# A change to a kernel

A Trainium2 kernel in raw Bass. Each change is traced through the code before it is run; then its result is given, and at the end why.

## The inputs

From the reference program:

~~~python
kernel_name = 'mk_gnn_preln_d4_gnn_r16_56ef97'
~~~

The reference program's inputs, by name, type and shape:

~~~text
x: float32 [3125, 128]
src: int32 [100000]
dst: int32 [100000]
edge_weight: float32 [100000]
L0_gnn_W_msg: float32 [2, 256, 256]
L0_gnn_b_msg: float32 [2, 256]
L0_gnn_W_ih: float32 [2, 384, 256]
L0_gnn_W_hh: float32 [2, 384, 128]
L0_gnn_b_ih: float32 [2, 384]
L0_gnn_b_hh: float32 [2, 384]
L1_gnn_W: float32 [128, 128]
L1_gnn_b: float32 [128]
L2_gnn_W_src: float32 [128, 128]
L2_gnn_b_src: float32 [128]
L2_gnn_W_dst: float32 [128, 128]
L2_gnn_b_dst: float32 [128]
L2_gnn_W_v: float32 [128, 128]
L2_gnn_b_v: float32 [128]
L3_gnn_W1: float32 [128, 128]
L3_gnn_b1: float32 [128]
L3_gnn_W_self: float32 [128, 128]
L3_gnn_W_neigh: float32 [128, 128]
L3_gnn_b_sage: float32 [128]
L3_gnn_W2: float32 [128, 128]
L3_gnn_b2: float32 [128]
~~~

## The kernel

This version passes the check below. Parts that the changes do not touch are left out, as marked.

~~~python
import concourse.bass as bass
from concourse import mybir
from contextlib import ExitStack
N = 3125
E = 100000
P = 128
F = 128
NBR = -(-N // P)
NB = 28
NG = NB // 4
TAIL = N - (NBR - 1) * P
TILE = 128
CT = 4
CE = CT * TILE
# ... lines 15 to 17 left out
EB = 7
TR = EB * P
FULL = E // TILE
REST = E - FULL * TILE
# ... lines 22 to 24 left out
WIN = 256
NT = -(-E // TILE)
NW = NT // 2
NCH = 7
CW = 512
MC = NCH * CW
X0 = N
PADC = MC - 1
ORDER = [6, 0, 1, 2, 3, 4, 5]
FIRST = [0, 1, 2, 3, 4, 5, 6]
AEV = [2, 1, 3, 4, 5, 6, 7]
GRP = [(b, min(4, NBR - b)) for b in range(0, NBR, 4)]
NQ = NCH * len(GRP)
NTL = NCH * NBR
# ... lines 39 to 49 stand in the diff
    ctx = ExitStack()
    with ctx:
        def sb(name, shape, dt=f32):
            return ctx.enter_context(nc.sbuf_tensor(name, shape, dt))
        def sem(name):
            return ctx.enter_context(nc.semaphore(name))
        def dram(name, shape, dt=f32):
            return nc.dram_tensor(name, shape, dt).ap()
        cut_d = dram("cut_d", (TR * TILE,), bf16)
        wsum_d = dram("wsum_d", (TR * TILE, 1))
        adj_d = dram("adj_d", (ADJ + NT * TILE, 2))
        cnt_d = dram("cnt_d", (NCH, P, NBR, CW), bf16)
        row_d = dram("row_d", (3, 2, TR * TILE), bf16)
        tab_sv = dram("tab_sv", (NBR * P, 2 * F))
        tab_d = dram("tab_d", (NBR * P, F))
        seg_d = dram("seg_d", (TR * TILE,), bf16)
        run_d = dram("run_d", (NC * CE + NB * P, F))
        run_z = run_d.rearrange("(p k e) f -> p k (e f)", p=P, e=7)
        frac_d = dram("frac_d", (NC * CE, 2 * F))
        X = sb("X", [P, NBR, F])
# ... lines 70 to 72 left out
        V = sb("V", [P, NB, F])
        HTx = sb("HTx", [P, NB * P + 1])
        HT = HTx[:, 0:NB * P]
# ... lines 76 to 86 left out
        bq = sb("bq", [96, 3 * P])
        bq3 = sb("bq3", [96, 3 * P], bf16)
        ident = sb("ident", [P, P])
        ones = sb("ones", [P, P])
        dst_i, src_i, w_t, dst_f = (VT[:, k * TR:(k + 1) * TR].rearrange("p (b e) -> p b e", e=TILE) for k in range(4))
        dst_i, src_i = dst_i.bitcast(i32), src_i.bitcast(i32)
        src_e = sb("src_e", [P, TR])
        head_e = sb("head_e", [P, TR])
        prev_i = sb("prev_i", [P, EB], i32)
        prev_f = sb("prev_f", [P, EB])
        zero = sb("zero", [P, TILE], bf16)
        masks = sb("masks", [P, 3, EB, TILE], bf16)
        keep_t, cut_t, seg_t = (masks[:, k, :, :] for k in range(3))
        onesb = sb("onesb", [P, TILE], bf16)
        identb = sb("identb", [P, P], bf16)
        nident = sb("nident", [P, P])
        tfirst_i = sb("tfirst_i", [P, EB], i32)
# ... lines 104 to 120 left out
        tails = HTx[0:1, 0:2 * TR].rearrange("p (u t) -> p u t", u=2)
        carry = HTx[0:1, 2 * TR:3 * TR + 1]
        cprev = sb("cprev", [P, EB])
# ... lines 124 to 131 left out
        G = sb("G", [P, R, CT, 2 * F])
        mring = sb("mring", [P, R, CE], bf16)
        ST = sb("ST", [P, 2, CE])
        OSF = sb("OSF", [P, 2, CT, 2 * F])
        OS = OSF[:, :, :, 0:F]
        RB = sb("RB", [P, 2 * CE + 1])
# ... lines 138 to 140 left out
        DN = HT[:, 0:2 * CE].rearrange("p (s e) -> p s e", s=2)
        sring = HT[:, 2 * CE:4 * CE].bitcast(bf16).rearrange("p (s e) -> p s e", s=R)
        M2 = sb("M2", [P, 2, 2, 512])
        Ee, NV = M2[:, 0, :, :], M2[:, 1, :, :]
        big = G[:, :, :, :].rearrange("p a b c -> p (a b c)")
# ... lines 146 to 151 left out
        EV = big[:, 0:2 * 4 * 256].rearrange("p (s k c) -> p s k c", s=2, c=256)
        TF = M2[:, :, :, :].rearrange("p a b c -> p (a b c)")[:, 0:EB * F].rearrange("p (b f) -> p b f", f=F)
        vf = V[:, :, :].rearrange("p b c -> p (b c)")
        P_t = V[:, 0:EB, :]
        lead = V[:, EB:2 * EB, :]
        head_t = V[:, 2 * EB:3 * EB, :]
        S_t = V[:, 3 * EB:4 * EB, :]
        m2 = M2[:, :, :, :].rearrange("p a b c -> p (a b c)")
        src_f, first_t = (m2[:, k * TR:(k + 1) * TR].rearrange("p (b e) -> p b e", e=TILE) for k in range(2))
        src_n = src_e[:, :].bitcast(i32)
# ... lines 162 to 168 stand in the diff
        adj = big[:, 0:4 * 2 * CW].rearrange("p (s c u) -> p s c u", s=4, u=2)
        resid = big[:, 0:NBR * F].rearrange("p (b f) -> p b f", f=F)
        onehot = m2.bitcast(bf16).rearrange("p (s k c) -> p s k c", s=2, c=CW)
        degb = big[:, 0:NBR * P]
        dst_t, prev_t, col_t, tmp_t, sel = vf[:, 0:784], vf[:, 784:784 + 785], vf[:, 1570:1570 + 784], vf[:, 2356:2356 + 784], vf[:, 3140:3140 + P]
        pay = D01[:, :, :].rearrange("p a b -> p (a b)")[:, 0:4 * NW].rearrange("p (w k u) -> p w k u", k=2, u=2)
        mk = masks[:, :, :, :].rearrange("p a b c -> p (a b c)")
        xsp = mk[:, 0:3 * CW].rearrange("p (m k f) -> p m k f", m=3, f=F)
        xdr = mk[:, 3 * CW:4 * CW].rearrange("p (k f) -> p k f", f=F)
        xcol_i = ST[:, :, :].rearrange("p a b -> p (a b)")[:, 0:784].bitcast(i32)
        rb = RB[:, :]
        xcols, xdeg = rb[:, 0:CW], rb[:, CW:2 * CW]
        osf = OSF[:, :, :, :].rearrange("p a b c -> p (a b c)").bitcast(bf16)
        ring = [osf[:, 0:2048], osf[:, 2048:4096], ST[:, :, :].rearrange("p a b -> p (a b)").bitcast(bf16),
                mring[:, :, :].rearrange("p a b -> p (a b)")]
        PS = ctx.enter_context(nc.psum_tensor("PS", [P, 8, 512], f32))
# ... lines 185 to 201 left out
        rowt = sem("rowt")
        rowsd = sem("rowsd")
        rowst = sem("rowst")
        rld = [sem(f"rld{k}") for k in range(4)]
        eqd = sem("eqd")
        prod = sem("prod")
        wrl = sem("wrl")
        summed = sem("summed")
# ... lines 210 to 231 left out
        nstep = sem("nstep")
        tr = sem("tr")
# ... lines 234 to 275 left out
        runz = sem("runz")
        bqz = sem("bqz")
        bqld = sem("bqld")
        bqd = sem("bqd")
        hdld = sem("hdld")
        prep2 = sem("prep2")
        keyed = sem("keyed")
# ... lines 283 to 305 left out
        def _(sp):
            sp.wait_ge(cleared, 4)
            for tile, name in ((src_i, "src"), (dst_i, "dst"), (w_t, "edge_weight")):
                nfull = FULL // P
                sp.dma_start(tile[:, 0:nfull, :], a[name][0:nfull * P * TILE].rearrange("(b p e) -> p b e", p=P, e=TILE)).then_inc(eld, 16)
                sp.dma_start(tile[0:FULL - nfull * P, nfull, :], a[name][nfull * P * TILE:FULL * TILE].rearrange("(p e) -> p e", e=TILE)).then_inc(eld, 16)
                sp.dma_start(tile[FULL - nfull * P:FULL - nfull * P + 1, nfull, 0:REST], a[name][FULL * TILE:E].rearrange("(o e) -> o e", o=1)).then_inc(eld, 16)
            whole = E // TR
            sp.dma_start(w_row[0:whole, :], a["edge_weight"][0:whole * TR].rearrange("(p e) -> p e", e=TR)).then_inc(wrl, 16)
            sp.dma_start(w_row[whole:whole + 1, 0:E - whole * TR], a["edge_weight"][whole * TR:E].rearrange("(o e) -> o e", o=1)).then_inc(wrl, 16)
            def fill(j):
                sp.dma_start(adj_d[j * SZ:(j + 1) * SZ, :].rearrange("(p k c) u -> p k (c u)", p=P, c=CW),
                             rb[:, 0:2 * CW].unsqueeze(1).to_broadcast([P, NBR, 2 * CW])).then_inc(fsem[j], 16)
            sp.wait_ge(zeroed, 1)
            fill(ORDER[0])
            for k, j in enumerate(ORDER):
                if k + 1 < NCH:
                    fill(ORDER[k + 1])
                if k + 2 == NCH:
                    ends = a["dst"][0:(NW - 1) * WIN].rearrange("(w e) -> w e", e=WIN)
                    for i, (p0, w0, n) in enumerate(((1, 0, 127), (0, 127, 128), (0, 255, 128), (0, 383, NW - 1 - 383))):
                        sp.dma_start(hd_i[p0:p0 + n, i:i + 1], ends[w0:w0 + n, WIN - 1:WIN], allow_slow_non_contiguous=True).then_inc(hdld, 16)
                    ends = a["dst"][0:FULL * TILE].rearrange("(t e) -> t e", e=TILE)
                    sp.dma_start(prev_i[1:P, 0:1], ends[0:P - 1, TILE - 1:TILE], allow_slow_non_contiguous=True).then_inc(prevld, 16)
                    sp.dma_start(prev_i[:, 1:EB - 1], ends[P - 1:(EB - 1) * P - 1, TILE - 1:TILE].rearrange("(b p) o -> p (b o)", p=P), allow_slow_non_contiguous=True).then_inc(prevld, 16)
# ... lines 331 to 344 stand in the diff
            def cnt_load(q):
                j, (b0, nb) = ORDER[q // len(GRP)], GRP[q % len(GRP)]
                sp.dma_start(ring[q % 4][:, 0:nb * CW].rearrange("p (b c) -> p b c", c=CW), cnt_d[j, :, b0:b0 + nb, :]).then_inc(cld[q % 4], 16)
            def cnt_store(q):
                j, (b0, nb) = FIRST[q // len(GRP)], GRP[q % len(GRP)]
                sp.wait_ge(cvt, (q // len(GRP)) * NBR + b0 + nb)
                sp.dma_start(cnt_d[j, :, b0:b0 + nb, :], ring[q % 4][:, 0:nb * CW].rearrange("p (b c) -> p b c", c=CW)).then_inc(cnst[q % 4], 16)
            def unzip_pass():
                sp.wait_ge(summed, NP)
# ... lines 354 to 379 left out
            def att_pass():
                sp.wait_ge(segst, 16)
                def load(h, c):
                    at = bass.ds(c * CE, CE)
                    sp.dma_start(GZ[:, h, :, :], run_d[at, :].rearrange("(k e) f -> e k f", e=TILE)).then_inc(gld[h], 16)
                    sp.dma_start(mring[:, h, :], cut_d[at].partition_broadcast(P)).then_inc(gld[h], 16)
                    sp.dma_start(sring[:, h, :], seg_d[at].partition_broadcast(P)).then_inc(gld[h], 16)
                def store(q, c):
                    sp.wait_ge(ev, c + 1)
                    sp.dma_start(frac_d[bass.ds(c * CE, CE), :].rearrange("(k e) f -> e k f", e=TILE), OSF[:, q, :, :]).then_inc(odma[q], 16)
# ... lines 390 to 414 left out
            sp.wait_ge(tfg, 16 * EB)
            at_tiles = run_d[0:NC * CE, :].rearrange("(t e) f -> t (e f)", e=TILE)[:, 0:F]
# ... lines 417 to 425 left out
            sp.dma_start(out[0:(NBR - 1) * P, :].rearrange("(j p) f -> p j f", p=P), X[:, 0:NBR - 1, :]).then_inc(zsem, 16)
            sp.dma_start(out[(NBR - 1) * P:N, :], X[0:TAIL, NBR - 1, :]).then_inc(zsem, 16)
            sp.wait_ge(zsem, 32)
        @block.gpsimd
        def _(pool):
            pool.memset(ident[:, :], 0.0).then_inc(cst, 1)
# ... lines 432 to 448 left out
            pool.affine_select(out=ident[:, :], in_=ident[:, :], compare_op=ALU.not_equal, fill=1.0, base=0,
# ... lines 450 to 452 left out
            def scatter():
                def issue(k, g, w):
                    pool.indirect_dma_start(adj_d, bass.IndirectOffsetOnAxis(ap=place[:, 2 * w + k:2 * w + k + 1], axis=0), pay[:, w, k, :], None).then_inc(sgr[k][g % 2], 16)
                def landed(k, g):
                    pool.wait_ge(sgr[k][g % 2], 16 * GW * (g // 2 + 1))
                pool.wait_ge(gated, 1)
                for g in range(NSG + 1):
                    if g < NSG:
# ... lines 461 to 468 stand in the diff
                        for w in range((g - 1) * GW, g * GW):
                            issue(1, g - 1, w)
                    if g >= 2:
                        landed(1, g - 2)
                        pool.sem_inc(gdn, 1)
                landed(1, NSG - 1)
                pool.sem_inc(gdn, 1)
            def last_sums():
# ... lines 477 to 480 left out
            def att_pass():
# ... lines 482 to 486 left out
                for b in range(EB):
# ... lines 488 to 501 left out
            pool.wait_ge(runz, 64)
# ... lines 503 to 508 left out
        def _(pe):
            def turn4(bank, blocks):
                for k, b in enumerate(blocks):
                    last = nc.tensor.transpose(PS[:, bank, k * P:(k + 1) * P], b, ident[:, :])
# ... lines 513 to 524 left out
            pe.wait_ge(eld, 16 * 9)
            for n, (tab, ready, b0) in enumerate(((src_f, srcd, 0), (w_t, srcd, 2), (dst_f, dstd, 4))):
                pe.wait_ge(ready, 1)
                for b in range(EB):
                    last = nc.tensor.transpose(PS[:, b0 + b // 4, (b % 4) * P:(b % 4 + 1) * P], tab[:, b, :], ident[:, :])
                last.then_inc(pst, 1)
            pe.wait_ge(cst2, 4)
            pe.wait_ge(prep2, 1)
            nc.tensor.matmul(PS[:, 6, 0:512], sel, dst_t[:, 0:512], start=True, stop=True)
            nc.tensor.matmul(PS[:, 7, 0:272], sel, dst_t[:, 512:784], start=True, stop=True).then_inc(pst, 1)
            pe.wait_ge(prep2, 2)
# ... lines 536 to 553 stand in the diff
                if n >= 2:
                    pe.wait_ge(tre, n - 1)
                turn4(4 + n % 2, [WN[:, b, :] for b in range(4 * g, min(4 * g + 4, NWB))]).then_inc(tr, 1)
                state["tr"] += 1
            pe.wait_ge(tre, state["tr"])
            for t in range(2):
                ih = WT[:, t * 13 + 4:t * 13 + 10, :].rearrange("p (q m) c -> p q m c", m=2)
                if t:
                    pe.wait_ge(cg, t)
                for half in range(2):
                    for m in range(2):
                        last = nc.tensor.matmul(PS[:, 6 + half, 0:384], WN[:, t * 13 + 2 * m + half, :], ih[:, :, m, :], start=m == 0, stop=m == 1)
                for m in range(2):
# ... lines 567 to 572 stand in the diff
                    last = nc.tensor.matmul(PS[0:1, 6 - 2 * u + b // 4, (b % 4) * P:(b % 4 + 1) * P], t[:, b, P - 1:P], ident[:, :], start=True, stop=True)
            last.then_inc(pst, 1)
            pe.wait_ge(carryd, 1)
            for b in range(EB):
                last = nc.tensor.matmul(PS[:, 6, b:b + 1], carry[0:1, b * P:(b + 1) * P], ones[0:1, 0:1], start=True, stop=True)
            last.then_inc(pst, 1)
            pe.wait_ge(segm, 1)
            for b in range(EB):
# ... lines 581 to 589 stand in the diff
                pe.wait_ge(tre, state["tr"])
                for ci in range(NCH):
                    s = ci % 2
                    if ci >= 2:
                        pe.wait_ge(aev0, ci - 1)
                    for b in range(NBR):
                        q = ci * len(GRP) + b // 4
                        pe.wait_ge(cvt, ci * NBR + b + 1)
                        rhs = ring[q % 4][:, (b % 4) * CW:(b % 4 + 1) * CW]
                        for k, h in enumerate((split1, split2, split3)):
                            nc.tensor.matmul(PS[:, s, :], h[:, b, :], rhs, start=b == 0 and k == 0, stop=b == NBR - 1 and k == 2, skip_group_check=True)
                        last = nc.tensor.matmul(PS[:, 2 + s, :], onesb[:, :], rhs, start=b == 0, stop=b == NBR - 1, skip_group_check=True)
# ... lines 602 to 627 left out
            def dense_pass(d, tile, after):
                f = {"n": 0}
                def fold(bank, w):
# ... lines 631 to 634 left out
                    for k in range(4):
                        for m in range(3):
                            last = nc.tensor.matmul(PS[:, bank, 0:w], xsp[:, m, k, :], onehot[:, s, k, 0:w], start=False, stop=k == 3 and m == 2, skip_group_check=True)
                    last.then_inc(acc, 1)
                for ci, j in enumerate(ORDER):
                    bank = 6 if ci == 0 else 4 + ci % 2
                    if ci >= 3:
                        pe.wait_ge(aev, NCH * (d - 1) + AEV[ci - 2])
                    for b in range(NBR):
                        tile(ci, b, PS[:, bank, :])
# ... lines 645 to 647 left out
                    else:
                        fold(bank, CW)
# ... lines 650 to 654 left out
            def counts(d, take):
                def tile(ci, b, o):
# ... lines 657 to 659 left out
                    rhs = ring[q % 4][:, (b % 4) * CW:(b % 4 + 1) * CW]
                    for k, h in enumerate((split1, split2, split3)):
# ... lines 662 to 670 left out
            def att_pass():
                pe.wait_ge(cst2, 2)
                def front(i, h, c, young):
# ... lines 674 to 678 left out
                    for k in range(CT):
                        o = PS[:, q, k * P:(k + 1) * P]
                        nc.tensor.matmul(o, G[:, h, k, 0:F], ident[:, :], is_transpose=True, start=k == 0, stop=False, skip_group_check=True)
                        last = nc.tensor.matmul(o, GZ[:, h, k, :], HM[:, q, k * P:(k + 1) * P], start=False, stop=False, skip_group_check=True)
                    last.then_inc(ga, 1)
                def lift(q, c):
                    pe.wait_ge(ge, c + 1)
                    nc.tensor.matmul(PS[:, q, :], ident[:, :], Ee[:, q, :], start=False, stop=True, skip_group_check=True).then_inc(leaky, 1)
# ... lines 687 to 697 left out
                def body(i, first, final):
                    for h in range(R):
# ... lines 700 to 707 left out
                        nc.tensor.matmul(PS[:, 4 + q, :], ident[:, :], RB[:, q * CE:(q + 1) * CE], start=True, stop=False)
# ... lines 709 to 726 left out
            for r in range(2):
# ... lines 728 to 732 left out
                def gates(g):
# ... lines 734 to 738 left out
                    for k in range(KB(g)):
                        n = slice(g * 512 + k * P, g * 512 + (k + 1) * P)
                        nc.tensor.matmul(PS[:, k, :], bmul[:, n], bgate[:, r, :], start=True, stop=False)
                        nc.tensor.matmul(PS[:, k, 0:256], HT[:, n], hh[:, 0:2, :], start=False, stop=False)
                        nc.tensor.matmul(PS[:, k, 384:512], HT[:, n], hh[:, 2, :], start=False, stop=False)
# ... lines 744 to 768 left out
            def xw(g):
                for k in range(KB(g)):
                    last = nc.tensor.matmul(PS[:, 6 + g % 2, k * P:(k + 1) * P], HT[:, g * 512 + k * P:g * 512 + (k + 1) * P], WD[:, 0, :], start=True, stop=True)
# ... lines 772 to 780 left out
            pe.wait_ge(bqd, 1)
            def qkv(g):
                for k in range(KB(g)):
                    o = PS[:, 4 * (g % 2) + k, 0:384]
                    nc.tensor.matmul(o, HT[:, g * 512 + k * P:g * 512 + (k + 1) * P], WT[:, 26:29, :], start=True, stop=False)
                    last = nc.tensor.matmul(o, onesb[0:96, :], bq3[:, :], start=False, stop=True)
# ... lines 787 to 793 left out
            product(lambda g: nc.tensor.matmul(PS[:, 6 + g % 2, 0:KB(g) * P], WD[:, 1, :], HT[:, g * 512:g * 512 + KB(g) * P], start=True, stop=True))
# ... lines 795 to 798 left out
            def scale(g):
# ... lines 800 to 802 left out
                for k in range(KB(g)):
                    b = 4 * g + k
                    last = nc.tensor.matmul(PS[:, n % 2, k * P:(k + 1) * P], invdeg[:, b:b + 1].to_broadcast([P, P]), ident[:, :], start=True, stop=True)
# ... lines 806 to 809 left out
            def hidden(g):
                n = slice(g * 512, g * 512 + KB(g) * P)
# ... lines 812 to 815 left out
            def last_product(g):
                for k in range(KB(g)):
                    nc.tensor.matmul(PS[:, 6 + g % 2, k * P:(k + 1) * P], HT[:, g * 512 + k * P:g * 512 + (k + 1) * P], WD[:, 4, :], start=True, stop=False)
# ... lines 819 to 822 left out
        def _(act):
# ... lines 824 to 836 left out
            def take_agg(d, cols, raw, after):
                raw()
                nc.scalar.activation(xcols[:, 0:NW], PS[:, 6, X0 - 6 * CW:X0 - 6 * CW + NW], ACT.Copy).then_inc(xev, 1)
                for n, ci in enumerate([1, 0, 2, 3, 4, 5, 6]):
                    j, bank = ORDER[ci], 6 if ci == 0 else 4 + ci % 2
                    act.wait_ge(acc, NCH * (d - 1) + n + 1)
                    nc.scalar.activation(cols[:, j * CW:j * CW + KB(j) * P], PS[:, bank, 0:KB(j) * P], ACT.Copy).then_inc(aev, 1)
# ... lines 844 to 888 left out
            for k, n in enumerate(("src", "v", "dst")):
                act.dma_start(WN[:, 26 + k, :], a[f"L2_gnn_W_{n}"]).then_inc(ldw, 16)
            for k, n in enumerate(("L1_gnn_W", "L3_gnn_W1", "L3_gnn_W_self", "L3_gnn_W_neigh", "L3_gnn_W2")):
# ... lines 892 to 898 left out
            for k, n in enumerate(("src", "v", "dst")):
                for m in range(3):
                    act.dma_start(bq[32 * m:32 * m + 1, k * P:(k + 1) * P], a[f"L2_gnn_b_{n}"].rearrange("(o f) -> o f", o=1)).then_inc(bqld, 16)
            act.wait_ge(cleared, 8)
            for t in range(2):
                act.dma_start(bgate[1:2, t, 0:384], a["L0_gnn_b_ih"][t:t + 1, :]).then_inc(ldb, 16)
                act.dma_start(bgate[2:3, t, 0:256], a["L0_gnn_b_hh"][t:t + 1, 0:256]).then_inc(ldb, 16)
                act.dma_start(bgate[2:3, t, 384:512], a["L0_gnn_b_hh"][t:t + 1, 256:384]).then_inc(ldb, 16)
            act.dma_start(X[:, 0:NBR - 1, :], a["x"][0:(NBR - 1) * P, :].rearrange("(j p) f -> p j f", p=P)).then_inc(xld, 16)
# ... lines 908 to 926 stand in the diff
                act.wait_ge(pwt, t + 1)
# ... lines 928 to 935 stand in the diff
                    s = ci % 2
                    act.wait_ge(gdone, (ci + 1) * len(GRP))
                    if ci == NCH - 1:
                        nc.scalar.activation(xcols[:, 0:NW], PS[:, s, X0 - 6 * CW:X0 - 6 * CW + NW], ACT.Copy)
                        nc.scalar.activation(xdeg[:, 0:NW], PS[:, 2 + s, X0 - 6 * CW:X0 - 6 * CW + NW], ACT.Copy).then_inc(xev, 1)
                    n = slice(j * CW, j * CW + KB(j) * P)
                    nc.scalar.activation(AT[:, n], PS[:, s, 0:KB(j) * P], ACT.Copy)
                    real = min(KB(j) * P, N - j * CW)
                    nc.scalar.activation(VT[:, j * CW:j * CW + real], PS[:, 2 + s, 0:real], ACT.Copy).then_inc(aev0, 1)
                for j in range(NCH):
                    act.wait_ge(fadd, j + 1)
                    n = slice(j * CW, j * CW + KB(j) * P)
                    nc.scalar.activation(bmul[0:1, n], degb[0:1, n], ACT.Copy).then_inc(dgr, 1)
            for r in range(2):
                if r:
                    take(groups(HT))
                def gates(g):
# ... lines 953 to 956 left out
                    n = slice(0, KB(g))
# ... lines 958 to 970 left out
            take(groups(HT))
# ... lines 972 to 981 left out
            take(groups(HT))
            for g in range(NG):
# ... lines 984 to 987 left out
                b0 = 4 * (g % 2)
                nc.scalar.activation(EV[:, g % 2, 0:n, :], PS[:, b0:b0 + n, 0:256], ACT.Copy)
                nc.scalar.activation(V[:, 4 * g:4 * g + n, :], PS[:, b0:b0 + n, 256:384], ACT.Copy).then_inc(mev, 1)
# ... lines 991 to 993 left out
            take(groups(HT))
# ... lines 995 to 1000 left out
            for g in range(NG):
                act.wait_ge(mm, state["mm"] + 1)
                nc.scalar.activation(groups(HT)[g], PS[:, 6 + g % 2, 0:KB(g) * P], ACT.Relu, bias=bcol[:, 1:2]).then_inc(mev, 1)
# ... lines 1004 to 1009 left out
        def _(dve):
            chain = {"n": 0}
            def step(ins):
                chain["n"] += 1
                ins.then_inc(nstep, 1)
                dve.wait_ge(nstep, chain["n"])
# ... lines 1016 to 1024 left out
            v.memset(X[:, NBR - 1:NBR, :], 0.0).then_inc(cleared, 4)
            v.memset(bq[:, :], 0.0).then_inc(bqz, 1)
            v.memset(bmul[:, :], 1.0)
            v.memset(onesb[:, :], 1.0)
# ... lines 1029 to 1041 left out
            pv = PS[:, :, :].rearrange("p b c -> p (b c)")
            v.tensor_copy(dst_t, pv[:, 2048:2048 + 784]).then_inc(prep2, 1)
            step(v.tensor_copy(src_e[:, :], pv[:, 0:TR]))
            step(v.tensor_tensor(col_t, col_t, dst_t, ALU.subtract))
            def parts(k, x):
                step(v.tensor_copy(pieces[:, 0, k, :], x))
                step(v.tensor_tensor(rest, x, pieces[:, 0, k, :], ALU.subtract))
                step(v.tensor_copy(pieces[:, 1, k, :], rest))
                return v.tensor_tensor(pieces[:, 2, k, :], rest, pieces[:, 1, k, :], ALU.subtract)
            dve.wait_ge(pst, 4)
            step(v.tensor_copy(prev_t[:, 1:785], pv[:, 3072:3072 + 784]))
            pairs = lambda t: t.rearrange("p (w k) -> p w k", k=2)
            step(v.tensor_tensor(pairs(tmp_t), pairs(dst_t), pairs(prev_t[:, 0:784])[:, :, 0:1].to_broadcast([P, 392, 2]), ALU.is_equal))
            step(v.tensor_tensor(col_t, col_t, tmp_t, ALU.mult))
            step(v.tensor_tensor(col_t, col_t, dst_t, ALU.add))
            step(v.tensor_scalar(col_t, col_t, float(PADC), None, ALU.min))
            step(v.tensor_copy(tmp_t.bitcast(i32), col_t))
            step(v.tensor_scalar(tmp_t.bitcast(i32), tmp_t.bitcast(i32), 9, None, ALU.logical_shift_right))
            step(v.tensor_copy(tmp_t, tmp_t.bitcast(i32)))
            step(v.scalar_tensor_tensor(col_t, tmp_t, float((NBR * P - 1) * CW), col_t, ALU.mult, ALU.add))
            v.memset(off_f[:, NT:TR], 0.0)
            step(v.scalar_tensor_tensor(off_f[:, 0:NT], src_e[:, 0:NT], float(CW), col_t[:, 0:NT], ALU.mult, ALU.add))
            dve.sem_inc(prep2, 1)
            step(v.tensor_copy(place[:, :], off_f[:, 0:NT]))
            dve.wait_ge(wrl, 32)
            step(parts(1, w_row))
            dve.wait_ge(rowt, 1)
            parts(0, pv[:, 2048:2048 + TR]).then_inc(rowsd, 1)
            firsts = dst_t[0:1, 0:2 * GW * NSG].rearrange("p (g t) -> p g t", t=2 * GW)[:, :, 0]
            lasts_t = prev_t[0:1, 1:1 + 2 * GW * NSG].rearrange("p (g t) -> p g t", t=2 * GW)[:, :, 2 * GW - 1]
            step(v.tensor_copy(gate_i[:, 0:NSG], lasts_t))
            step(v.tensor_scalar(gate_i[:, 0:NSG], gate_i[:, 0:NSG], 9, None, ALU.logical_shift_right))
            step(v.tensor_copy(gate_f[:, 0:NSG], gate_i[:, 0:NSG]))
            step(v.tensor_scalar(gate_f[:, 0:NSG], gate_f[:, 0:NSG], 2.0, float(NCH), ALU.add, ALU.min))
            step(v.tensor_copy(gate_i[:, 0:NSG], gate_f[:, 0:NSG]))
            for j in range(6):
# ... lines 1078 to 1083 stand in the diff
                x, c, h = X[:, 0:NBR, :], A[:, 0:NBR, :], H[:, 0:NBR, :]
                step(v.tensor_reduce(mean[:, 0:NBR], x, AX.X, ALU.add))
                step(v.tensor_scalar(mean[:, 0:NBR], mean[:, 0:NBR], 1.0 / F, None, ALU.mult))
                step(v.tensor_tensor(c, x, bc(mean), ALU.subtract))
                step(v.tensor_tensor(h, c, c, ALU.mult))
                step(v.tensor_reduce(tmpn[:, 0:NBR], h, AX.X, ALU.add))
                v.tensor_scalar(tmpn[:, 0:NBR], tmpn[:, 0:NBR], 1.0 / F, EPS, ALU.mult, ALU.add).then_inc(lnv, 1)
# ... lines 1091 to 1128 stand in the diff
            step(v.tensor_tensor(keep_t[:, :, 0], dst_f[:, :, 0], prev_f[:, :], ALU.is_equal))
            v.tensor_scalar(cut_t, keep_t, BIG, -BIG, ALU.mult, ALU.add).then_inc(cutd, 1)
            for b in range(EB):
                v.tensor_tensor_scan(P_t[:, b, :], keep_t[:, b, :], w_t[:, b, :], 0.0, ALU.mult, ALU.add)
                last = v.tensor_tensor_scan(lead[:, b, :], keep_t[:, b, :], zero[:, :], 1.0, ALU.mult, ALU.add)
            last.then_inc(tailsd, 1)
            step(v.tensor_scalar(prev_f[:, :], dst_f[:, :, 0], float(NBR * P - 1), None, ALU.min))
            step(v.tensor_copy(tfirst_i[:, :], prev_f[:, :]))
            step(v.tensor_scalar(src_f, keep_t, -1.0, 1.0, ALU.mult, ALU.add))
            step(v.memset(src_f[:, :, 0], 0.0))
            for b in range(EB):
                step(v.tensor_tensor_scan(first_t[:, b, :], onesb[:, :], src_f[:, b, :], 0.0, ALU.mult, ALU.add))
            step(v.tensor_copy(seg_t, first_t))
            step(v.memset(src_f[:, :, 0], 1.0))
            step(v.scalar_tensor_tensor(head_t, first_t, 1.0, src_f, ALU.add, ALU.mult))
            v.tensor_scalar(head_t, head_t, -1.0, None, ALU.add).then_inc(segm, 1)
            dve.wait_ge(pst, 5)
            v.memset(carry[:, 0:1], 0.0)
            v.tensor_copy(tails[:, 0, :], pv[0:1, 3072:3072 + TR])
            step(v.tensor_copy(tails[:, 1, :], pv[0:1, 2048:2048 + TR]))
            v.tensor_tensor_scan(carry[:, 1:TR + 1], tails[:, 1, :], tails[:, 0, :], 0.0, ALU.mult, ALU.add).then_inc(carryd, 1)
            dve.wait_ge(pst, 6)
            step(v.tensor_copy(cprev[:, :], PS[:, 6, 0:EB]))
            for b in range(EB):
                last = v.scalar_tensor_tensor(S_t[:, b, :], lead[:, b, :], cprev[:, b:b + 1], P_t[:, b, :], ALU.mult, ALU.add)
            last.then_inc(wsumd, 1)
            dve.wait_ge(hdld, 64)
            step(v.tensor_copy(hd[:, :], hd_i[:, :]))
            for j in range(NCH):
                v.tensor_scalar(hdj[:, j, :], hd[:, :], float(-j * CW), None, ALU.add)
# ... lines 1159 to 1172 stand in the diff
            v.memset(VT[:, N:NBR * P], 0.0)
            def gathered():
                for g in range(NG):
                    dve.wait_ge(agg[g], 16 * KB(g))
            def split(h, scratch):
                step(v.tensor_copy(split1, h))
                step(v.tensor_tensor(scratch, h, split1, ALU.subtract))
                step(v.tensor_copy(split2, scratch))
                step(v.tensor_tensor(split3[:, :, :], scratch, split2, ALU.subtract))
                dve.sem_inc(hsr, 1)
            def hots(s, j):
                for k in range(4):
                    last = v.tensor_scalar(onehot[:, s, k, :], iota_c[:, :], hdj[:, j, k:k + 1], None, ALU.is_equal)
                last.then_inc(ohd, 1)
            def split_extras(d, bank):
                dve.wait_ge(xtr, d + 1)
                x = [xsp[:, m, :, :].rearrange("p k f -> p (k f)") for m in range(3)]
                step(v.tensor_copy(x[0], PS[:, bank, :]))
                step(v.tensor_tensor(xcols, PS[:, bank, :], x[0], ALU.subtract))
                step(v.tensor_copy(x[1], xcols))
                v.tensor_tensor(x[2], xcols, x[1], ALU.subtract).then_inc(xrd, 1)
            def first_pass():
# ... lines 1195 to 1199 left out
                for n in range(NCH + 1):
# ... lines 1201 to 1204 left out
                    if n >= 1:
                        j, s = n - 1, (n - 1) % 2
                        c = slice(j * CW, j * CW + KB(j) * P)
                        dve.wait_ge(fold0, j + 1)
                        dve.wait_ge(aev0, j + 1)
                        v.tensor_tensor(AT[:, c], AT[:, c], PS[:, 4 + s, 0:KB(j) * P], ALU.add)
                        step(v.tensor_tensor(degb[:, c], VT[:, c], PS[:, 6 + s, 0:KB(j) * P], ALU.add))
                        v.tensor_tensor(VT[:, c], degb[:, c], HT[:, c], ALU.mult).then_inc(fadd, 1)
# ... lines 1213 to 1215 left out
                dve.sem_inc(degd, 1)
            def places():
                dve.wait_ge(pfx, 1)
                r_ = slice(0, NBR)
                step(v.tensor_copy(cum[:, r_], PS[:, 7, 32:32 + NBR]))
                step(v.tensor_tensor_scan(offs[:, r_], ones[:, r_], cum[:, r_], 0.0, ALU.mult, ALU.add))
                step(v.tensor_tensor(offs[:, r_], offs[:, r_], cum[:, r_], ALU.subtract))
                step(v.tensor_tensor(cum[:, r_], offs[:, r_], PS[:, 7, 0:NBR], ALU.add))
                step(v.tensor_tensor(trow[:, r_], cum[:, r_], deg[:, r_], ALU.add))
                step(v.tensor_scalar(trow[:, r_], trow[:, r_], -1.0, 0.0, ALU.add, ALU.max))
                v.tensor_copy(last_i[:, r_], trow[:, r_]).then_inc(lasts, 1)
                dve.wait_ge(lasts, 1)
                step(v.tensor_scalar(trow[:, r_], nval[:, r_], float(NC * CE), None, ALU.add))
                step(v.tensor_tensor(cum[:, r_], cum[:, r_], trow[:, r_], ALU.subtract))
                step(v.tensor_tensor(cum[:, r_], cum[:, r_], has[:, r_], ALU.mult))
                step(v.tensor_tensor(cum[:, r_], cum[:, r_], trow[:, r_], ALU.add))
# ... lines 1232 to 1234 left out
                step(v.tensor_tensor(invdeg[:, :], invdeg[:, :], has[:, :], ALU.mult))
            def dense_pass(d, after):
# ... lines 1237 to 1242 left out
                for ci, j in enumerate(ORDER):
# ... lines 1244 to 1252 left out
            def unzip(ci):
                for b in range(NBR):
# ... lines 1255 to 1260 left out
                    v.tensor_copy(ring[q % 4][:, (b % 4) * CW:(b % 4 + 1) * CW], pairs[:, :, 3]).then_inc(cvt, 1)
            def att_pass():
# ... lines 1263 to 1265 left out
                dve.sem_inc(gstaged, 1)
# ... lines 1267 to 1270 left out
                def heads(i, h, c):
                    dve.wait_ge(gld[h], 48 * i + 48)
                    v.tensor_tensor(HM[:, h % 2, :].rearrange("p (k e) -> p k e", e=TILE),
                                    sring[:, h, :].rearrange("p (k e) -> p k e", e=TILE),
                                    head_e[:, bass.ds(c * CT, CT)].unsqueeze(2).to_broadcast([P, CT, TILE]),
                                    ALU.is_equal).then_inc(hm, 1)
                def weighted(h, c):
# ... lines 1278 to 1280 left out
                    v.tensor_tensor(NV[:, q, :], D01[:, q, CE:2 * CE], PS[:, 6 + q, :], ALU.mult).then_inc(gback, 1)
                def denominator(h, c, young, chunk0):
# ... lines 1283 to 1287 left out
                    v.tensor_tensor_scan(DN[:, q, :], PS[:, 4 + q, :], D01[:, q, CE:2 * CE], DN[:, 1 - q, CE - 1:CE], ALU.mult, ALU.add).then_inc(gback, 1)
                def numerator(h, c):
                    q = h % 2
                    dve.wait_ge(gback, GB * c + 1)
                    v.tensor_tensor_scan(ST[:, q, :], PS[:, 4 + q, :], NV[:, q, :], ST[:, 1 - q, CE - 1:CE], ALU.mult, ALU.add).then_inc(gback, 1)
                def body(i, first, final):
                    for h in range(R):
# ... lines 1295 to 1303 left out
                        v.tensor_tensor_scan(RB[:, e0 + 1:e0 + CE + 1], mring[:, h, :], PS[:, q, :], RB[:, e0:e0 + 1], ALU.add, ALU.max).then_inc(gfront, 1)
# ... lines 1305 to 1316 left out
                    body(i, False, False)
                body(IT - 1, False, True)
                weighted((NC - 1) % R, NC - 1)
                denominator((NC - 1) % R, NC - 1, False, False)
                numerator((NC - 1) % R, NC - 1)
            st = {"gr": 0, "inv": 0}
            dve.wait_ge(h_ready, 1)
            dve.wait_ge(maskst, 16)
# ... lines 1325 to 1331 stand in the diff
                    split(H[:, 0:NBR, :], V[:, 0:NBR, :])
                    dve.wait_ge(tre, TRE_R1)
                    v.tensor_tensor(VT[:, 0:NBR * P], degb, HT[:, 0:NBR * P], ALU.mult).then_inc(vtd, 1)
                def gates(g):
                    n = st["gr"]
                    kk = slice(4 * g, 4 * g + KB(g))
                    dve.wait_ge(gact, 2 * n + 1)
                    cd = cand.rearrange("p (k c) -> p k c", c=P)[:, 0:KB(g), :]
                    tn = tnh.rearrange("p (k c) -> p k c", c=P)[:, 0:KB(g), :]
                    oz = omz.rearrange("p (k c) -> p k c", c=P)[:, 0:KB(g), :]
                    step(v.tensor_tensor(cd, rgate.rearrange("p (k c) -> p k c", c=P)[:, 0:KB(g), :], PS[:, 0:KB(g), 384:512], ALU.mult))
                    v.tensor_tensor(cd, cd, PS[:, 0:KB(g), 256:384], ALU.add).then_inc(gdve, 1)
                    dve.wait_ge(gact, 2 * n + 2)
                    step(v.tensor_tensor(tn, tn, H[:, kk, :], ALU.subtract))
                    step(v.tensor_tensor(tn, tn, oz, ALU.mult))
                    step(v.tensor_tensor(tn, tn, has[:, kk].unsqueeze(2).to_broadcast([P, KB(g), F]), ALU.mult))
                    v.tensor_tensor(H[:, kk, :], H[:, kk, :], tn, ALU.add).then_inc(gdve, 1)
                    st["gr"] += 1
                if r == 0:
# ... lines 1351 to 1354 left out
                    dve.sem_inc(h_ready, 1)
# ... lines 1356 to 1360 left out
            step(v.tensor_tensor(wlast[:, :], wlast[:, :], has[:, :], ALU.mult))
            step(v.tensor_scalar(wlast[:, :], wlast[:, :], 1.0, None, ALU.add))
# ... lines 1363 to 1366 left out
            step(v.tensor_tensor(dis[:, :], dis[:, :], wlast[:, :], ALU.mult))
            step(v.tensor_tensor(X[:, 0:NBR, :], X[:, 0:NBR, :], H[:, 0:NBR, :], ALU.add))
# ... lines 1369 to 1372 left out
            r_ = slice(0, NBR)
            step(v.tensor_tensor(A[:, r_, :], A[:, r_, :], V[:, r_, :], ALU.add))
            step(v.tensor_tensor(A[:, r_, :], A[:, r_, :], bc(dis), ALU.mult))
            step(v.tensor_tensor(A[:, r_, :], A[:, r_, :], b1bc[:, :].unsqueeze(1).to_broadcast([P, NBR, F]), ALU.add))
            step(v.tensor_tensor(X[:, r_, :], X[:, r_, :], A[:, r_, :], ALU.add))
# ... lines 1378 to 1382 left out
            step(v.tensor_tensor(A[:, r_, :], A[:, r_, :], H[:, r_, :], ALU.mult))
            step(v.tensor_tensor(A[:, r_, :], A[:, r_, :], bc(has), ALU.mult))
            step(v.tensor_tensor(X[:, r_, :], X[:, r_, :], A[:, r_, :], ALU.add))
# ... lines 1386 to 1389 left out
            def scale(g):
# ... lines 1391 to 1393 left out
                c = slice(g * 512, g * 512 + KB(g) * P)
                v.tensor_tensor(AT[:, c], AT[:, c], PS[:, n % 2, 0:KB(g) * P], ALU.mult).then_inc(scl, 1)
# ... lines 1396 to 1398 left out
            v.tensor_tensor(X[:, r_, :], X[:, r_, :], H[:, r_, :], ALU.add).then_inc(osem, 1)
# ... lines 1400 to 1424 left out
~~~

## The check

Each version is built for the chip and then run in the instruction-level simulator with its race detector on. The run must end, and the outputs must be finite and agree with the reference within bounds. A version can fail by a data race, a semaphore race, a deadlock, NaN or inf, wrong values, a read of memory that it has not written, or a refusal by the build. The simulator fills memory that was never written with NaN and refuses most reads of bytes that still belong to an earlier tile.

## Change 1, to the kernel above

~~~diff
--- before.py
+++ after.py
@@ -39,11 +39,8 @@
 ADJ = NBR * P * MC
 GW = 17
 NSG = NW // GW
-NP = -(-NW // 2)
-PA = 128
+NP = -(-NW // 4)
 PC = 512
-KBANK = [0, 1, 4, 5]
-WBANK = [2, 3, 6, 7]
 def build(nc, a, out):
     f32, bf16, i32 = mybir.dt.float32, mybir.dt.bfloat16, mybir.dt.int32
     ALU, ACT, AX = mybir.AluOpType, mybir.ActivationFunctionType, mybir.AxisListType
@@ -162,7 +159,7 @@
         halves = AH[:, :, :].bitcast(bf16)
         split1, split2 = halves[:, :, 0:F], halves[:, :, F:2 * F]
         off_f = big[:, 0:TR]
-        sums = [big[:, TR:TR + 4 * PC], M2[:, :, :, :].rearrange("p a b c -> p (a b c)"), HT[:, 0:4 * PC]]
+        sums = [big[:, TR:TR + 6 * PC], vf[:, 0:6 * PC], HT[:, 0:6 * PC]]
         pieces = HT[:, 0:3 * TR].bitcast(bf16).rearrange("p (m k c) -> p m k c", m=3, k=2)
         rest = HT[:, 3 * TR:4 * TR]
         w_row = mring[:, :, :].rearrange("p a b -> p (a b)").bitcast(f32)[:, 0:TR]
@@ -331,14 +328,14 @@
                     sp.dma_start(prev_i[0:FULL - (EB - 1) * P + 1, EB - 1:EB], ends[(EB - 1) * P - 1:FULL, TILE - 1:TILE], allow_slow_non_contiguous=True).then_inc(prevld, 16)
                 sp.wait_ge(fsem[j], 16)
                 sp.sem_inc(filled, 1)
+            for k in range(4):
+                sp.dma_start(run_z[:, k * 29:(k + 1) * 29, :], rb[:, 0:896].unsqueeze(1).to_broadcast([P, 29, 896])).then_inc(runz, 16)
             sp.wait_ge(cutd, 1)
             sp.dma_start(cut_d.rearrange("(b p e) -> p b e", p=P, e=TILE), cut_t).then_inc(maskst, 16)
             sp.wait_ge(segm, 1)
             sp.dma_start(seg_d.rearrange("(b p e) -> p b e", p=P, e=TILE), seg_t).then_inc(segst, 16)
             sp.wait_ge(wsumd, 1)
             sp.dma_start(wsum_d.rearrange("(b p e) o -> p b (e o)", p=P, e=TILE), S_t).then_inc(wsumst, 16)
-            for k in range(4):
-                sp.dma_start(run_z[:, k * 29:(k + 1) * 29, :], rb[:, 0:896].unsqueeze(1).to_broadcast([P, 29, 896])).then_inc(runz, 16)
             def adj_load(order, n):
                 j, b = order[n // NBR], n % NBR
                 sp.dma_start(adj[:, n % 4, :, :], adj_v[j, b * P:(b + 1) * P, :, :]).then_inc(tld[n % 4], 16)
@@ -461,8 +458,8 @@
                         pool.wait_ge(filled, pool.value_load(gate_i[0:1, g:g + 1], min_val=1, max_val=NCH))
                         pool.sem_inc(opened, 1)
                         for w in range(g * GW, (g + 1) * GW):
-                            if w % 2 == 0 or w == g * GW:
-                                pool.wait_ge(summed, w // 2 + 1)
+                            if w % 4 == 0 or w == g * GW:
+                                pool.wait_ge(summed, w // 4 + 1)
                             issue(0, g, w)
                     if g >= 1:
                         landed(0, g - 1)
@@ -536,18 +533,16 @@
             for b in range(EB):
                 last = nc.tensor.transpose(PS[:, 4 + b // 4, (b % 4) * P:(b % 4 + 1) * P], off_f[:, b:b + (P - 1) * EB + 1:EB], ident[:, :])
             last.then_inc(rowt, 1)
-            def merge(start, stop):
-                for j in range(start, stop):
-                    g, s = j // 2, j % 2
-                    if s == 0:
-                        pe.wait_ge(rld[g % 4], 16 * (g // 4 + 1))
-                    if j >= 4:
-                        pe.wait_ge(prod, j - 3)
-                    for k, bank in enumerate((KBANK[j % 4], WBANK[j % 4])):
-                        last = nc.tensor.matmul(PS[:, bank, :], onesb[0:3, :], ring[g % 4][0:3, (2 * k + s) * PC:(2 * k + s + 1) * PC], start=True, stop=True)
+            def merge():
+                for j in range(NP):
+                    b0 = 4 * (j % 2)
+                    pe.wait_ge(rld[j % 4], 16 * (j // 4 + 1))
+                    if j >= 2:
+                        pe.wait_ge(prod, j - 1)
+                    for k in range(2):
+                        for s in range(2):
+                            last = nc.tensor.matmul(PS[:, b0 + 2 * k + s, :], onesb[0:3, :], ring[j % 4][0:3, (2 * k + s) * PC:(2 * k + s + 1) * PC], start=True, stop=True)
                     last.then_inc(keyed, 1)
-            merge(0, PA)
-            pe.wait_ge(prod, PA)
             pe.wait_ge(ldw, 16 * 20)
             for g in range(8):
                 n = state["tr"]
@@ -567,6 +562,8 @@
                     last = nc.tensor.matmul(PS[0:1, 4, 0:384], bmcol[:, t, m:m + 1], ih[:, :, m, :], start=m == 0, stop=m == 1)
                 last.then_inc(pwt, 1)
             pe.wait_ge(cg, 2)
+            merge()
+            pe.wait_ge(prod, NP)
             pe.wait_ge(tailsd, 1)
             for u, t in enumerate((P_t, lead)):
                 for b in range(EB):
@@ -581,9 +578,7 @@
                 last = nc.tensor.transpose(PS[:, 4 + b // 4, (b % 4) * P:(b % 4 + 1) * P], head_t[:, b, :], ident[:, :])
             last.then_inc(pst, 1)
             pe.wait_ge(h_ready, 1)
-            merge(PA, NP)
             pe.wait_ge(hsr, 1)
-            pe.wait_ge(prod, NP)
             turn_nodes(lambda b: H[:, b, :])
             def first_pass():
                 pe.wait_ge(summed, NP)
@@ -908,19 +903,14 @@
             act.dma_start(X[0:TAIL, NBR - 1, :], a["x"][(NBR - 1) * P:N, :]).then_inc(xld, 16)
             def row_load(g):
                 act.dma_start(ring[g % 4][0:3, :].rearrange("m (k c) -> m k c", k=2), row_d[:, :, g * 2 * PC:(g + 1) * 2 * PC]).then_inc(rld[g % 4], 16)
-            def merge(start, stop):
-                for g in range(start // 2, stop // 2):
-                    if g + 4 < -(-NP // 2):
-                        act.wait_ge(keyed, 2 * g + 2)
-                        row_load(g + 4)
+            def merge():
+                for g in range(NP - 4):
+                    act.wait_ge(keyed, g + 1)
+                    row_load(g + 4)
             act.wait_ge(rowsd, 1)
             for m in range(3):
                 for k in range(2):
                     act.dma_start(row_d[m, k, :].rearrange("(p c) -> p c", p=P), pieces[:, m, k, :]).then_inc(rowst, 16)
-            act.wait_ge(rowst, 96)
-            for g in range(4):
-                row_load(g)
-            merge(0, PA)
             take([wt[:, g * 512:min((g + 1) * 512, NWB * P)] for g in range(8)])
             act.wait_ge(ldb, 96)
             for t in range(2):
@@ -928,8 +918,11 @@
                 for half in range(2):
                     nc.scalar.activation(US[:, t, half, :], PS[:, 6 + half, 0:384], ACT.Copy)
                 nc.scalar.activation(bgate[0:1, t, 0:384], PS[0:1, 4, 0:384], ACT.Copy).then_inc(cg, 1)
+            act.wait_ge(rowst, 96)
+            for g in range(4):
+                row_load(g)
+            merge()
             ln_sqrt(1)
-            merge(PA, NP)
             take(groups(HT))
             def first_pass():
                 for ci, j in enumerate(FIRST):
@@ -1078,6 +1071,14 @@
                 step(v.tensor_scalar(gate_f[:, 0:NSG], firsts, float((j + 1) * CW), 0.0, ALU.is_lt, ALU.add, accum_out=gate_f[:, NSG + j:NSG + j + 1]))
             step(v.tensor_scalar(gate_f[:, NSG:NSG + 6], gate_f[:, NSG:NSG + 6], 1.0, None, ALU.max))
             v.tensor_copy(gate_i[:, NSG:NSG + 6], gate_f[:, NSG:NSG + 6]).then_inc(gated, 1)
+            dve.wait_ge(bqld, 16 * 9)
+            step(v.tensor_copy(bq3[:, :], bq[:, :]))
+            for m in range(2):
+                for p in range(32 * (m + 1), 96, 32):
+                    r = slice(p, p + 32)
+                    step(v.tensor_tensor(bq[r, :], bq[r, :], bq3[r, :], ALU.subtract))
+                    step(v.tensor_copy(bq3[r, :], bq[r, :]))
+            dve.sem_inc(bqd, 1)
             def bc(t):
                 return t[:, 0:NBR].unsqueeze(2).to_broadcast([P, NBR, F])
             def layernorm(n):
@@ -1091,38 +1092,42 @@
                 dve.wait_ge(lns, n)
                 step(v.reciprocal(rstd[:, 0:NBR], rstd[:, 0:NBR]))
                 v.scalar_tensor_tensor(h, c, 0.0, bc(rstd), ALU.max, ALU.mult).then_inc(h_ready, 1)
-            def merge(start, stop):
+            def merge():
                 def shaped(j):
-                    n = min(2 * j + 2, NW) - 2 * j
-                    T = sums[j % 3].rearrange("p (u x) -> p u x", u=2)[:, :, 0:n * PC]
-                    return n, T, T.rearrange("p u (w k e) -> p u w k e", w=n, k=2)
-                def rows(bank, n):
-                    return PS[:, bank, 0:n * WIN].rearrange("p (w e) -> p w e", w=n).unsqueeze(2).to_broadcast([P, n, 2, WIN])
+                    n = min(4 * j + 4, NW) - 4 * j
+                    T = sums[j % 3].rearrange("p (u x) -> p u x", u=2)
+                    return n, T[:, :, 0:n * TILE].rearrange("p u (w e) -> p u w e", e=TILE), T[:, :, n * TILE:3 * n * TILE].rearrange("p u (w e) -> p u w e", e=WIN)
+                def rows(j, k, n):
+                    return PS[:, 4 * (j % 2) + 2 * k:4 * (j % 2) + 2 * k + 2, :].rearrange("p b c -> p (b c)")[:, 0:n * WIN].rearrange("p (w e) -> p w e", e=WIN)
                 def equal(j):
-                    n, _, T = shaped(j)
-                    keys = off_f[:, 4 * j:4 * j + 2 * n].rearrange("p (w k) -> p w k", k=2).unsqueeze(3).to_broadcast([P, n, 2, WIN])
+                    n, T0, T1 = shaped(j)
+                    keys = off_f[:, 8 * j:8 * j + 2 * n].rearrange("p (w k) -> p w k", k=2).unsqueeze(3)
                     dve.wait_ge(keyed, j + 1)
                     if j >= 3:
                         dve.wait_ge(summed, j - 2)
-                    v.tensor_tensor(T[:, 1, :, :, :], rows(KBANK[j % 4], n), keys, ALU.is_equal).then_inc(eqd, 1)
+                    v.tensor_tensor(T0[:, 1, :, :], rows(j, 0, n)[:, :, 0:TILE], keys[:, :, 0, :].to_broadcast([P, n, TILE]), ALU.is_equal)
+                    v.tensor_tensor(T1[:, 1, :, :], rows(j, 0, n), keys[:, :, 1, :].to_broadcast([P, n, WIN]), ALU.is_equal).then_inc(eqd, 1)
                 def product(j):
-                    n, _, T = shaped(j)
+                    n, T0, T1 = shaped(j)
                     dve.wait_ge(eqd, j + 1)
-                    v.tensor_tensor(T[:, 0, :, :, :], T[:, 1, :, :, :], rows(WBANK[j % 4], n), ALU.mult).then_inc(prod, 1)
+                    v.tensor_tensor(T0[:, 0, :, :], T0[:, 1, :, :], rows(j, 1, n)[:, :, 0:TILE], ALU.mult)
+                    v.tensor_tensor(T1[:, 0, :, :], T1[:, 1, :, :], rows(j, 1, n), ALU.mult).then_inc(prod, 1)
                 def total(j):
-                    n, T, _ = shaped(j)
+                    n, T0, T1 = shaped(j)
                     dve.wait_ge(prod, j + 1)
-                    v.tensor_reduce(pay[:, 2 * j:2 * j + n, :, :].rearrange("p w k u -> p u (w k)"), T.rearrange("p u (x e) -> p u x e", e=WIN), AX.X, ALU.add).then_inc(summed, 1)
-                equal(start)
-                equal(start + 1)
-                for j in range(start, stop):
-                    if j > start:
+                    s = pay[:, 4 * j:4 * j + n, :, :].rearrange("p w k u -> p k u w")
+                    v.tensor_reduce(s[:, 0, :, :], T0, AX.X, ALU.add)
+                    v.tensor_reduce(s[:, 1, :, :], T1, AX.X, ALU.add).then_inc(summed, 1)
+                equal(0)
+                equal(1)
+                for j in range(NP):
+                    if j >= 1:
                         total(j - 1)
                     product(j)
-                    if j + 2 < stop:
+                    if j + 2 < NP:
                         equal(j + 2)
-                total(stop - 1)
-            merge(0, PA)
+                total(NP - 1)
+            merge()
             dve.wait_ge(prevld, 48)
             step(v.tensor_copy(prev_f[:, :], prev_i[:, :]))
             v.tensor_tensor(keep_t[:, :, 1:TILE], dst_f[:, :, 1:TILE], dst_f[:, :, 0:TILE - 1], ALU.is_equal)
@@ -1159,14 +1164,6 @@
             step(v.tensor_copy(identb[:, :], ident[:, :]))
             dve.wait_ge(pst, 7)
             step(v.tensor_copy(head_e[:, :], pv[:, 2048:2048 + TR]))
-            dve.wait_ge(bqld, 16 * 9)
-            step(v.tensor_copy(bq3[:, :], bq[:, :]))
-            for m in range(2):
-                for p in range(32 * (m + 1), 96, 32):
-                    r = slice(p, p + 32)
-                    step(v.tensor_tensor(bq[r, :], bq[r, :], bq3[r, :], ALU.subtract))
-                    step(v.tensor_copy(bq3[r, :], bq[r, :]))
-            dve.sem_inc(bqd, 1)
             dve.wait_ge(xld, 32)
             dve.wait_ge(pwt, 2)
             layernorm(1)
@@ -1325,7 +1322,6 @@
             dve.wait_ge(segst, 16)
             dve.wait_ge(wsumst, 16)
             split(H[:, 0:NBR, :], V[:, 0:NBR, :])
-            merge(PA, NP)
             for r in range(2):
                 if r:
                     dve.wait_ge(h_ready, 2)
~~~

### Trace

1. The diff, hunk by hunk:
- Constants: NP = ceil(391/4) = 98; PA, KBANK and WBANK go.
- `sums`: three slots of 6*512 = 3072 fp32, in `big` from 896, in `vf` from 0, in `HT` from 0.
- SP: the four `run_z` stores move ahead of the `cutd` wait (`rb`, `run_d`, `runz`).
- Pool: waits on `summed` at `w // 4 + 1`.
- PE: one `merge()`, moved behind `cg` 2, four banks per trip. The merge that stood between `rowt` and the `ldw` wait is gone, with its `prod` wait.
- PE: the second merge after `h_ready` is gone.
- ACT: `rowst` wait, row loads and merge move behind the weight take and the `cg` increments.
- DVE: the `bq`/`bq3` block moves ahead of merge; merge is split into T0 (128 wide) and T1 (256 wide); the late merge is gone.

2. Sizes. The last slot of `big` ends at 896 + 3072 = 3968. `ring[3]`, cut from `mring`, needs R*512 = 2048 elements, so R = 4 and G holds 4*4*256 = 4096. `vf` holds 28*128 = 3584 and `HT` the same. Each slot splits into u = 2 halves of 1536 = 4*128 + 4*256. The last trip j = 97 has n = 391 - 388 = 3: T0 takes 0:384 and T1 384:1152. Keys are `off_f[:, 776:782]`, and `NT` is 782. All are in bounds.

3. Do the new slots hit live data? `vf[:, 0:3072]` covers `dst_t`, `prev_t`, `col_t` and most of `tmp_t`. Their last printed readers are `firsts` and `lasts_t` in the gate code, before merge on the same engine, several steps earlier. PE's read of `dst_t` is covered by `dve.wait_ge(pst, 4)`. `HT` holds `pieces`; equal(2) writes there only after `keyed` 3, which needs `rld`, loaded after `act.wait_ge(rowst, 96)`. Both close.

4. Is a 128-wide sum for k = 0 right? An edge in the first tile whose key also appears in the second gets only a partial sum. Pool issues k = 1 of group g-1 after `landed(0, g - 1)`, so the full 256-wide sum lands later on that row. Where the key is absent from the second tile, the tile sum is already complete. Duplicates inside one DMA carry equal values. This closes as to values. `pay` rearranged to `p k u w` gives [P, 2, n], matching the reduction of [P, 2, n, e].

5. Merge by hand. PE at j = 0 writes banks 0..3 and at j = 1 banks 4..7; at j = 2 it waits `prod` 1. DVE does equal(0), equal(1), product(0), then equal(2) needs `keyed` 3, which product(0) released. At j = 50, equal(52) needs `summed` 50, given by total(49). At j = 97 the load in slot 1 is its 25th, and the wait is 16*(97//4+1) = 400. ACT loads g = 4..97 after `keyed` g+1 in range(94). There is no cycle. Bank reuse is covered: `prod` >= j-1 includes product(j-2), which stands behind equal(j-2).

6. Pool: w = 390 waits 390//4 + 1 = 98 = NP. `pay[:, 4j:4j+n]` is complete at `summed` j+1. Closed.

7. The `bq` block waits for `bqld` 144. ACT issues those nine DMAs before its `rowsd` wait, and `rowsd` comes earlier in DVE's program anyway. The move cannot block. The `run_z` stores read `rb` zeros already behind the fills' `zeroed` wait; nothing printed writes `rb` sooner than before.

8. The removed PE block. PE first does `transpose(PS[:, 4 + b // 4, ...], off_f[...])` for b = 0..6, filling bank 4 and columns 0:384 of bank 5, then `last.then_inc(rowt, 1)`. DVE does `dve.wait_ge(rowt, 1)` and `parts(0, pv[:, 2048:2048 + TR])`. Offset 2048 is bank 4, column 0, and 896 columns reach into bank 5. `parts` reads `x` twice: in the copy to `pieces[:, 0, k, :]` and in the subtract into `rest`. Only its last instruction increments `rowsd`.

9. What does PE do next on those banks? After the change: `pe.wait_ge(ldw, 16 * 20)`, then for g = 0 `n = state["tr"]`, a wait on `tre` only `if n >= 2`, then `turn4(4 + n % 2, ...)`. With n = 0 that writes bank 4, and with n = 1 bank 5. Is DVE's read finished by then? The only wait met is `ldw`, which counts weight loads. The printed ACT weight loads stand before `act.wait_ge(rowsd, 1)`, with no `ldw` increment between that wait and the take. So `ldw` can reach 320 without `rowsd`.

10. Which line ordered this before? The old `merge(0, PA)` waited on `rld`; ACT loaded rows only after `rowst` 96, whose stores came after `rowsd`. The old `pe.wait_ge(prod, PA)` added a second tie. Both left that place, and the new merge stands behind `cg` 2, after the transposes. PE has no wait on `rowsd`, nor on any DVE increment following those reads, before g = 0.

11. Could another wait rescue it? `prep2` 2 and `cst2` are met before the `rowt` transposes, hence before DVE's reads. `tre` comes from ACT's take, which sits behind `rowsd`, and would order n = 2 onward, but the first two turns are unguarded. The initial value of `state["tr"]` lies in left-out lines; the conditional `if n >= 2` fits a start at 0. The hunk and the lines following it leave no gap where a PE wait could hide.

12. Consequence under the Trainium skill's PSUM page: a TensorE write and a VectorE read on one bank and quadrant together are a collision, and the engines need a semaphore by bank. Here they also touch the same bytes: turn 0 overwrites bank 4 keys while `parts(0, ...)` may be reading them. If the weights arrive late the values come out right, but the order is still missing.

13. Later removals. After `h_ready`, PE goes to `hsr` and `turn_nodes`. `pe.wait_ge(prod, NP)` now stands before `tailsd`, so banks 4 to 7 are free for the tails. ACT's reads of banks 4, 6 and 7 are closed by `pe.wait_ge(cg, 2)` before merge.

14. The merge arithmetic, slots and counts hold. The fault is the lost order between DVE's key reads in banks 4 and 5 and PE's first two weight turns. It is present whatever the timing, so the race detector should report unordered PSUM accesses, before any value comparison matters.

Verdict before the run: it fails with a data race (chance of passing: 7 in 100).

### Result

The version failed with a data race.

~~~text
PsumBankConflict: PSUM bank conflict (core 0): DVE READ(PS) and the earlier PE WRITE(PS) both use PSUM bank 4, partitions 0-31, and nothing orders them: the earlier instruction is PE instruction #34 and engine DVE is only synchronized with PE instructions through #30.
Prior Instruction I-7200 :  PE Matmult out=[dt.float32@PS_set+2432:[[4096, 128], [1, 128]]] in=[dt.float32@ident_set:[[128, 128], [1, 128]], dt.float32@AH_set+384:[[6400, 128], [1, 128]]] start_tensor_calc=True stop_tensor_calc=True is_transpose=True tile_size=(128, 128) tile_position=(0, 0)  update:S[tr]++1
Current Instruction I-12819 : DVE TensorCopy wait:S[rowt]>=1 out=[dt.bfloat16@HTx_set:[[7170, 128], [1, 896]]] in=[dt.float32@PS_set+2048:[[4096, 128], [1, 896]]]  update:S[nstep]++1
~~~

## Trying a fix

Steps 8 to 11 found this. The DVE TensorCopy waiting on rowt is the first read in `parts(0, ...)`; PE #34, writing PS+2432, is the fourth transpose of turn 0, in bank 4. PE needs `rowsd` before turn 0.

~~~diff
--- before.py
+++ after.py
@@ -544,4 +544,5 @@
                             last = nc.tensor.matmul(PS[:, b0 + 2 * k + s, :], onesb[0:3, :], ring[j % 4][0:3, (2 * k + s) * PC:(2 * k + s + 1) * PC], start=True, stop=True)
                     last.then_inc(keyed, 1)
+            pe.wait_ge(rowsd, 1)
             pe.wait_ge(ldw, 16 * 20)
             for g in range(8):
~~~

The increment of `rowsd` sits on the last instruction of `parts(0, ...)`, so both reads of banks 4 and 5 end before turns 0 and 1. DVE reaches it with only `wrl`, `rowt` and earlier waits, so no cycle appears. ACT's wait for the same count of 1 is unaffected. The remaining risk is a second fault in the merge slots, which now reach into `vf` and further into `HT`, against aliases in left-out lines. Chance of passing: 82 in 100.

The patched version passed the check.

The pass confirms that `rowsd` orders DVE's key reads before the weight turns in banks 4 and 5, and that it brings no deadlock; the patched version was not run on a chip. It cures the fault. It gives up the overlap of the first turns with `parts(0, ...)`, its closing subtract included, which reads no PSUM. The feared alias fault did not show. No run tested each moved hunk alone.

## Why change 1 failed

The deciding rule is in the Trainium skill's PSUM page: two engines on one bank and quadrant need an order between them. Before the change, PE's row wait on `rld` in the early `merge(0, PA)`, behind `rowst` and `rowsd`, stood between DVE's reads and the first turn. A chip could raise `PSUM_COLLISION` or lose the keys if the timings meet; not run.

The trace in hindsight. Steps 8 to 10 decided it: same banks, same reader, and the lost `rld` and `prod` waits. Step 6 is false in "w = 390 waits 390//4 + 1 = 98": the test is `w % 4 == 0 or w == g * GW`, and 390 % 4 = 2, while its group g = 22 starts at 374. The last wait for 98 is at w = 388, so the conclusion stands. Step 11 rested on a left-out start value of `state["tr"]`; the bank 4 write in the message fits 0. The bank 5 turn that the trace also named is not in the message; in the patched version the one wait before g = 0 covers both. The passing run supports the merge counts of step 5 in the simulator only.

To carry over. When a block of matmuls is moved later on PE, list the waits that leave with it, and check whether the next PE write into each PSUM bank and quadrant is still ordered behind the last read or write there by another engine.
